# Feed-forward stage: the shared expert's second half is rescheduled around the routed-tile loop on the tensor, scalar, vector and sync engines

A Trainium2 kernel in raw Bass, reviewed for correctness before it was run.

## The reference

~~~python
import numpy as np
import jax
import jax.numpy as jnp
def _softmax(x, axis=-1):
    return jax.nn.softmax(x, axis=axis)
def _gelu(x):
    return jax.nn.gelu(x, approximate=True)
def _silu(x):
    return jax.nn.silu(x)
def _sigmoid(x):
    return jax.nn.sigmoid(x)
def _layernorm(x, axis=-1, eps=1e-05):
    m = jnp.mean(x, axis=axis, keepdims=True)
    v = jnp.var(x, axis=axis, keepdims=True)
    return (x - m) / jnp.sqrt(v + eps)
def _scatter_add(tgt, idx, src, axis=0):
    return tgt.at[idx].add(src)
def _segment_sum(src, seg, n):
    return jax.ops.segment_sum(src, seg, n)
kernel_name = 'mk_hybrid_d1_jaxref_r4_32e7fc'
def setup_inputs(seed: int=0):
    np.random.seed(seed)
    _w = jnp.asarray
    def _L0_attn_a_setup():
        import jax, jax.numpy as jnp
        import numpy as np
        B, S, D = (2, 512, 512)
        H, DH = (16, 128)
        key = jax.random.key(seed)
        k1, k2, k3 = jax.random.split(key, 3)
        x = jax.random.normal(k1, (B, S, D), dtype=jnp.float32)
        w_in = jax.random.normal(k2, (3 * H * DH, D), dtype=jnp.float32) * (1.0 / np.sqrt(D))
        w_out = jax.random.normal(k3, (D, H * DH), dtype=jnp.float32) * (1.0 / np.sqrt(H * DH))
        return {'x': x, 'w_in': w_in, 'w_out': w_out}
    _L0_attn_a_in = _L0_attn_a_setup()
    def _L0_attn_b_setup():
        import jax, jax.numpy as jnp
        import numpy as np
        B, S, D = (2, 512, 512)
        H = 16
        Q_LORA, KV_LORA = (384, 128)
        ROPE_DIM, NOPE_DIM, V_DIM = (64, 64, 128)
        Q_HEAD_DIM = NOPE_DIM + ROPE_DIM
        ROPE_THETA, ROPE_RATIO = (10000.0, 1.0)
        def _rope_tables(seq_len):
            half = ROPE_DIM // 2
            inv_freq = ROPE_RATIO / ROPE_THETA ** (jnp.arange(half, dtype=jnp.float32) * 2.0 / ROPE_DIM)
            freqs = jnp.arange(seq_len, dtype=jnp.float32)[:, None] * inv_freq[None, :]
            return (jnp.cos(freqs), jnp.sin(freqs))
        def _apply_rope(x, cos, sin):
            x_even = x[..., 0::2]
            x_odd = x[..., 1::2]
            r_even = x_even * cos - x_odd * sin
            r_odd = x_odd * cos + x_even * sin
            return jnp.stack([r_even, r_odd], axis=-1).reshape(x.shape)
        key = jax.random.key(seed)
        ks = jax.random.split(key, 6)
        std = 0.02
        return {'hidden_states': jax.random.normal(ks[0], (B, S, D), jnp.float32), 'Wqa': jax.random.normal(ks[1], (D, Q_LORA), jnp.float32) * std, 'Wqb': jax.random.normal(ks[2], (Q_LORA, H * Q_HEAD_DIM), jnp.float32) * std, 'Wkva': jax.random.normal(ks[3], (D, KV_LORA + ROPE_DIM), jnp.float32) * std, 'Wkvb': jax.random.normal(ks[4], (KV_LORA, H * (NOPE_DIM + V_DIM)), jnp.float32) * std, 'Wo': jax.random.normal(ks[5], (H * V_DIM, D), jnp.float32) * std}
    _L0_attn_b_in = _L0_attn_b_setup()
    def _L0_ffn_setup():
        import jax, jax.numpy as jnp
        import numpy as np
        K = 2
        def gelu(v):
            return jax.nn.gelu(v, approximate=False)
        key = jax.random.key(seed)
        ks = jax.random.split(key, 10)
        B, S, D, H, E = (4, 512, 512, 256, 8)
        SH = 2 * H
        u = lambda k_, shape, b: jax.random.uniform(k_, shape, jnp.float32, -b, b)
        return {'x': jax.random.normal(ks[0], (B, S, D), jnp.float32), 'gate_w': u(ks[1], (D, E), 1.0 / D), 'w1': u(ks[2], (E, D, H), 1.0 / D), 'b1': u(ks[3], (E, H), 1.0 / np.sqrt(D)), 'w2': u(ks[4], (E, H, D), 1.0 / H), 'b2': u(ks[5], (E, D), 1.0 / np.sqrt(H)), 'shared_w1': u(ks[6], (D, SH), 1.0 / D), 'shared_b1': u(ks[7], (SH,), 1.0 / np.sqrt(D)), 'shared_w2': u(ks[8], (SH, D), 1.0 / SH), 'shared_b2': u(ks[9], (D,), 1.0 / np.sqrt(SH))}
    _L0_ffn_in = _L0_ffn_setup()
    _d = {'L0_attn_a_x': _L0_attn_a_in['x'], 'L0_attn_a_w_in': _L0_attn_a_in['w_in'], 'L0_attn_a_w_out': _L0_attn_a_in['w_out'], 'L0_attn_b_Wqa': _L0_attn_b_in['Wqa'], 'L0_attn_b_Wqb': _L0_attn_b_in['Wqb'], 'L0_attn_b_Wkva': _L0_attn_b_in['Wkva'], 'L0_attn_b_Wkvb': _L0_attn_b_in['Wkvb'], 'L0_attn_b_Wo': _L0_attn_b_in['Wo'], 'L0_ffn_gate_w': _L0_ffn_in['gate_w'], 'L0_ffn_w1': _L0_ffn_in['w1'], 'L0_ffn_b1': _L0_ffn_in['b1'], 'L0_ffn_w2': _L0_ffn_in['w2'], 'L0_ffn_b2': _L0_ffn_in['b2'], 'L0_ffn_shared_w1': _L0_ffn_in['shared_w1'], 'L0_ffn_shared_b1': _L0_ffn_in['shared_b1'], 'L0_ffn_shared_w2': _L0_ffn_in['shared_w2'], 'L0_ffn_shared_b2': _L0_ffn_in['shared_b2']}
    _x0 = _d['L0_attn_a_x']
    _d['L0_attn_a_x'] = jax.random.normal(jax.random.fold_in(jax.random.key(seed), 1), (4, 512, 512), dtype=_x0.dtype)
    del _x0
    return _d
def reference(L0_attn_a_x, L0_attn_a_w_in, L0_attn_a_w_out, L0_attn_b_Wqa, L0_attn_b_Wqb, L0_attn_b_Wkva, L0_attn_b_Wkvb, L0_attn_b_Wo, L0_ffn_gate_w, L0_ffn_w1, L0_ffn_b1, L0_ffn_w2, L0_ffn_b2, L0_ffn_shared_w1, L0_ffn_shared_b1, L0_ffn_shared_w2, L0_ffn_shared_b2):
    def _L0_attn_a_ref(x, w_in, w_out):
        import jax, jax.numpy as jnp
        import numpy as np
        B, S, D = (2, 512, 512)
        H, DH = (16, 128)
        b, s, _ = x.shape
        projected = jnp.einsum('bsd,ed->bse', x, w_in)
        projected = projected.reshape(b, s, H, 3 * DH)
        q, k, v = jnp.split(projected, 3, axis=-1)
        scores = jnp.einsum('bqhd,bkhd->bhqk', q, k) * (1.0 / np.sqrt(DH))
        causal_mask = jnp.tril(jnp.ones((s, s), dtype=bool))
        scores = jnp.where(causal_mask, scores, jnp.float32(-jnp.inf))
        attn = jax.nn.softmax(scores, axis=-1)
        out = jnp.einsum('bhqk,bkhd->bqhd', attn, v)
        out = out.reshape(b, s, H * DH)
        return jnp.einsum('bse,de->bsd', out, w_out)
    def _L0_attn_b_ref(hidden_states, Wqa, Wqb, Wkva, Wkvb, Wo):
        import jax, jax.numpy as jnp
        import numpy as np
        B, S, D = (2, 512, 512)
        H = 16
        Q_LORA, KV_LORA = (384, 128)
        ROPE_DIM, NOPE_DIM, V_DIM = (64, 64, 128)
        Q_HEAD_DIM = NOPE_DIM + ROPE_DIM
        ROPE_THETA, ROPE_RATIO = (10000.0, 1.0)
        def _rope_tables(seq_len):
            half = ROPE_DIM // 2
            inv_freq = ROPE_RATIO / ROPE_THETA ** (jnp.arange(half, dtype=jnp.float32) * 2.0 / ROPE_DIM)
            freqs = jnp.arange(seq_len, dtype=jnp.float32)[:, None] * inv_freq[None, :]
            return (jnp.cos(freqs), jnp.sin(freqs))
        def _apply_rope(x, cos, sin):
            x_even = x[..., 0::2]
            x_odd = x[..., 1::2]
            r_even = x_even * cos - x_odd * sin
            r_odd = x_odd * cos + x_even * sin
            return jnp.stack([r_even, r_odd], axis=-1).reshape(x.shape)
        b, s, _ = hidden_states.shape
        scale = Q_HEAD_DIM ** (-0.5)
        q_latent = hidden_states @ Wqa
        q = (q_latent @ Wqb).reshape(b, s, H, Q_HEAD_DIM)
        q = jnp.transpose(q, (0, 2, 1, 3))
        q_nope, q_pe = (q[..., :NOPE_DIM], q[..., NOPE_DIM:])
        kv_comp = hidden_states @ Wkva
        c_kv, k_pe = (kv_comp[..., :KV_LORA], kv_comp[..., KV_LORA:])
        cos, sin = _rope_tables(s)
        q_pe = _apply_rope(q_pe, cos, sin)
        k_pe = _apply_rope(k_pe, cos, sin)
        kv = (c_kv @ Wkvb).reshape(b, s, H, NOPE_DIM + V_DIM)
        kv = jnp.transpose(kv, (0, 2, 1, 3))
        k_nope, v = (kv[..., :NOPE_DIM], kv[..., NOPE_DIM:])
        k_pe_b = jnp.broadcast_to(k_pe[:, None], (b, H, s, ROPE_DIM))
        q_full = jnp.concatenate([q_nope, q_pe], axis=-1)
        k_full = jnp.concatenate([k_nope, k_pe_b], axis=-1)
        scores = jnp.einsum('bhqd,bhkd->bhqk', q_full, k_full) * scale
        causal = jnp.tril(jnp.ones((s, s), dtype=bool))
        scores = jnp.where(causal[None, None], scores, jnp.finfo(scores.dtype).min)
        probs = jax.nn.softmax(scores, axis=-1)
        attn = jnp.einsum('bhqk,bhkd->bhqd', probs, v)
        out = jnp.transpose(attn, (0, 2, 1, 3)).reshape(b, s, H * V_DIM)
        return out @ Wo
    def _L0_ffn_ref(x, gate_w, w1, b1, w2, b2, shared_w1, shared_b1, shared_w2, shared_b2):
        import jax, jax.numpy as jnp
        import numpy as np
        K = 2
        def gelu(v):
            return jax.nn.gelu(v, approximate=False)
        B, S, D = x.shape
        E = gate_w.shape[1]
        xf = x.reshape(-1, D)
        logits = xf @ gate_w
        top_logits, top_idx = jax.lax.top_k(logits, K)
        top_gates = jax.nn.softmax(top_logits, axis=-1)
        gates = jnp.sum(jax.nn.one_hot(top_idx, E, dtype=xf.dtype) * top_gates[..., None], axis=1)
        h = gelu(jnp.einsum('nd,edh->neh', xf, w1) + b1)
        out_e = jnp.einsum('neh,ehd->ned', h, w2) + b2
        routed = jnp.einsum('ne,ned->nd', gates, out_e)
        shared = gelu(xf @ shared_w1 + shared_b1) @ shared_w2 + shared_b2
        return (routed + shared).reshape(B, S, D)
    x = L0_attn_a_x
    x = x + _L0_attn_a_ref(_layernorm(x, axis=-1), L0_attn_a_w_in, L0_attn_a_w_out)
    x = x + _L0_ffn_ref(_layernorm(x, axis=-1), L0_ffn_gate_w, L0_ffn_w1, L0_ffn_b1, L0_ffn_w2, L0_ffn_b2, L0_ffn_shared_w1, L0_ffn_shared_b1, L0_ffn_shared_w2, L0_ffn_shared_b2)
    x = x + _L0_attn_b_ref(_layernorm(x, axis=-1), L0_attn_b_Wqa, L0_attn_b_Wqb, L0_attn_b_Wkva, L0_attn_b_Wkvb, L0_attn_b_Wo)
    x = x + _L0_ffn_ref(_layernorm(x, axis=-1), L0_ffn_gate_w, L0_ffn_w1, L0_ffn_b1, L0_ffn_w2, L0_ffn_b2, L0_ffn_shared_w1, L0_ffn_shared_b1, L0_ffn_shared_w2, L0_ffn_shared_b2)
    return x
_drawn_inputs = setup_inputs
def setup_inputs(seed=0):
    import zlib
    import numpy as np
    out = dict(_drawn_inputs(seed))
    spreads = {}
    factors = {'L0_attn_b_Wqa': 8.0,
     'L0_attn_b_Wqb': 8.0,
     'L0_attn_b_Wkva': 3.727,
     'L0_attn_b_Wkvb': 3.785,
     'L0_attn_b_Wo': 3.716,
     'L0_ffn_w1': 8.0,
     'L0_ffn_b1': 8.0,
     'L0_ffn_w2': 8.0,
     'L0_ffn_shared_w1': 8.0,
     'L0_ffn_shared_b1': 8.0,
     'L0_ffn_shared_w2': 8.0}
    for name, (base, spread) in spreads.items():
        noise = np.random.default_rng([zlib.crc32(name.encode()), seed]).standard_normal(out[name].shape)
        drawn = base * np.exp(spread * noise) if base else spread * noise
        out[name] = jnp.asarray(drawn.astype(out[name].dtype))
    for name, factor in factors.items():
        out[name] = (out[name] * factor).astype(out[name].dtype)
    return out
~~~

## The kernel before

This version passed the check below.

Parts that the change does not touch are left out, as marked.

~~~python
from contextlib import ExitStack
import numpy as np
import concourse.bass as bass
from concourse import mybir
F32 = mybir.dt.float32
F32R = mybir.dt.float32r
BF16 = mybir.dt.bfloat16
I32 = mybir.dt.int32
U32 = mybir.dt.uint32
ALU = mybir.AluOpType
ACT = mybir.ActivationFunctionType
AX = mybir.AxisListType
P = 128
D = 512
KD = D // P
B = 4
S = 512
NT = S // P
H = 16
DH = 128
HALF = 64
QUARTER = 32
KQ = 3
E = 8
SHARED = 2
TOKENS = B * NT
CAP = B * S
TILES = B * S * 2 // P + E - 1
BLOCKS = E * (CAP // P) + 16
PIECES = 24
ROW = D + 16
STARTS = [0, 2 * NT, 3 * NT, TOKENS]
GROUPS = len(STARTS) - 1
GT = 2 * NT
WCOLS = 2 * (1024 + 1024)
SLOT = WCOLS + 264
HF = 256
KH = HF // P
SCALE = float(DH) ** -0.5
EPS = 1e-5
BIG = 1.0e30
FLT_MAX = 3.0e38
HI, LO = 0, 1
PT_MOV = [(0, 0, 512), (512, 128, 384), (1152, 256, 256), (896, 256, 256)]
PT_ZERO = 896
PT_COLS = 1408
S_AT = [0, 128, 384, 768]
S_COLS = 1280
# ... lines 49 to 64 left out
CONSTS = 7
# ... lines 66 to 79 left out
COUNT_SET = 9
# ... lines 81 to 144 left out
OPEN = -1
# ... lines 146 to 450 left out
def attend_vector(nc, dve, m, a, mla, first=nothing, mid=nothing, after=nothing):
# ... lines 452 to 465 left out
    def probs_lo(u):
        for g, (dst, n, src) in enumerate(((0, 512, 0), (512, 384, 1), (1024, 384, 2))):
            dve.wait_ge(a.pt_hi, 3 * u + g + 1)
            nc.vector.tensor_tensor(m.pt_lo[:, dst:dst + n], m.bank[src][:, 0:n],
                                    m.pt_hi[:, dst:dst + n].bitcast(F32), ALU.subtract).then_inc(a.pt_lo, 1)
    def rest(out, bank, hi, done):
        return nc.vector.tensor_tensor(out, bank, hi.bitcast(F32), ALU.subtract).then_inc(done, 1)
    def step(h, odd, b, n1, n2, new=True, mid=None, hook=nothing):
# ... lines 474 to 492 left out
        if new and not mla:
            dve.wait_ge(a.q_hi, s + 1)
            rest(m.q[LO][:, :], m.bank[3][:, :], m.q[HI][:, :], a.q_lo)
        hook(b, 0)
        if n1:
            probs_lo(u)
        if new:
            dve.wait_ge(a.k_hi, s + 1)
            if mla:
                rest(m.xT[LO][0:HALF, b, KQ, :], m.bank[4][0:HALF, :], m.xT[HI][0:HALF, b, KQ, :], a.k_lo)
                if b == 0:
                    dve.wait_ge(a.wo_hi, h + 1)
                    flat = m.bank[3][:, :].rearrange("p (a n) -> p a n", a=1)
                    rest(m.wo[LO][:, one(h % 2), :], flat, m.wo[HI][:, one(h % 2), :], a.wo_lo)
            else:
                rest(m.k[LO][:, :], m.bank[4][:, :], m.k[HI][:, :], a.k_lo)
            hook(b, 1)
            hook(b, 2)
        if n2:
            add_output(v, bv, (2, 3))
        if n1:
            dve.wait_ge(a.o_hi, u + 1)
            rest(m.o[LO][:, :], m.bank[5][:, :], m.o[HI][:, :], a.o_lo)
        if new and not mla and not odd:
            for half in range(2):
                dve.wait_ge(a.v_hi, pair_values(h, odd, b) - 2 + 2 * half)
                for other in range(2):
                    hi, lo = (values_part(part, half) for part in values_of(m, other, b))
                    rest(lo, values_bank(m, half, other), hi, a.v_lo)
        hook(b, 3)
    def steps(h, odd):
# ... lines 524 to 619 left out
PAIRS = H // 2
PAIR_PARTS = ((0, 512), (896, 1536), (512, 896), (896, 1536))
# ... lines 622 to 814 left out
def mla_vector(nc, dve, m, a, mid=nothing, late=nothing, after=nothing):
# ... lines 816 to 828 left out
    def probs_lo(u):
        for g, (dst, n, src) in enumerate(((0, 512, 0), (512, 384, 1), (1024, 384, 2))):
            dve.wait_ge(a.pt_hi, 3 * u + g + 1)
            nc.vector.tensor_tensor(m.pt_lo[:, dst:dst + n], m.bank[src][:, 0:n],
                                    m.pt_hi[:, dst:dst + n].bitcast(F32), ALU.subtract).then_inc(a.pt_lo, 1)
    def rest(out, bank, hi, done):
        return nc.vector.tensor_tensor(out, bank, hi.bitcast(F32), ALU.subtract).then_inc(done, 1)
    def step(p, b, odd, n1, n2, new=True, mid=None):
# ... lines 837 to 856 left out
        if new:
            dve.wait_ge(a.k_hi, s + 1)
            rest(m.xT[LO][0:HALF, b, KQ, :], m.bank[4][HALF * odd:HALF * odd + HALF, :], m.xT[HI][0:HALF, b, KQ, :], a.k_lo)
        if n2:
            add_output(v, bv, odd, (2, 3))
        if new and b == 0:
            dve.wait_ge(a.wo_hi, 2 * p + odd + 1)
            flat = m.bank[3][:, :].rearrange("p (a n) -> p a n", a=1)
            rest(m.wo[LO][:, one(odd), :], flat, m.wo[HI][:, one(odd), :], a.wo_lo)
        if n1:
            dve.wait_ge(a.o_hi, u + 1)
            rest(m.o[LO][:, :], m.bank[5][:, :], m.o[HI][:, :], a.o_lo)
    def steps(p):
        for b in range(B):
# ... lines 871 to 912 left out
def mla_sync(nc, sp, m, a, w_dram, wo_dram):
# ... lines 914 to 917 left out
    over_pairs(sp, pair)
def prepare_sync(sp, m, wr, ws, xs_d):
    blank = m.blank.rearrange("p (r d) -> p r d", r=1).to_broadcast([P, BLOCKS // PIECES, ROW])
    blanks = [t.rearrange("(h r p) d -> h p r d", p=P, h=PIECES) for t in xs_d]
    def prepare(j):
# ... lines 923 to 929 left out
        sp.wait_ge(m.prep_lo, 2 * j + 2)
        out = ws[one(j), :, :].rearrange("j p n -> p (j n)")
        sp.dma_start(out[:, 0:1024], m.prep_hi_t.bitcast(F32)).then_inc(m.prep_stored, 16)
        sp.dma_start(out[:, 1024:2048], m.raw_lo.bitcast(F32)).then_inc(m.prep_stored, 16)
# ... lines 934 to 957 left out
SMALL = 16 * 5
# ... lines 959 to 970 left out
LATENT_BANK = [0, 1, 2, 5, 6]
# ... lines 972 to 1058 left out
READ = 2
RANKED = 6
PICKED = 14
PLACED = 20
CHAIN = 20
# ... lines 1064 to 1126 left out
RAMP = slice(0, E)
REGION = slice(E, 2 * E)
STEPS16 = slice(2 * E, 2 * E + 16)
COUNT = slice(2 * E + 16, 2 * E + 16 + TILES)
TOKEN = slice(COUNT.stop, COUNT.stop + TOKENS)
PAD = slice(TOKEN.stop, TOKEN.stop + 2)
PADS = slice(PAD.stop, PAD.stop + TILES)
TABLE = PADS.stop
E_AT, R_AT, END_AT = 0, TILES, 2 * TILES
# ... lines 1136 to 1161 left out
TABLES = 12
TABLES_OUT = 3
Y_BANK = [2, 5, 6, 7]
HQ_SLOT = [0, 1, 0, 1, 0, 0, 1, 0]
HQ_BEFORE = [None, None, 0, 1, 2, 4, 3, 5]
T_BANK = [3, 4]
H_BANK = [2, 7]
OUT_BANK = [5, 6]
RING = 6
Y_RING = 3
# ... lines 1172 to 1175 left out
def ffn_tensor(nc, pe, m, n, f, g, rt, a, L, tail=nothing):
    r, s0 = 2 * L + 1, 2 * B * L
    i0 = TILES * L
    def up(v, b, j):
        s = s0 + v
        ge(pe, f.gelu_done, KH * s - KH + j + 1)
        w = (m.pt_hi, m.pt_lo) if v == B else m.w
        for k in range(KD):
            if v in (0, B + 1) and j == 0 and k == 0:
                pe.wait_ge(f.w1_in, 32 * (SHARED * L + v // B + 1))
            if v == B and j == 0 and k == 0:
                pe.wait_ge(f.w1b_in, 32 * (L + 1))
            at = slice(k * HF + j * P, k * HF + j * P + P)
            last = product(nc, m.bank[j][:, :], w[HI][:, at], w[LO][:, at],
                           m.xT[HI][:, b, k, :], m.xT[LO][:, b, k, :], k == 0, k == KD - 1)
        last.then_inc(f.up_done, 1)
    def down(v, tiles, placed=0):
        s = s0 + v
        if tiles[0] == 0:
            pe.wait_ge(f.h_lo, KH * (s + 1))
            if v == 0:
                pe.wait_ge(f.w2_in, 32 * (L + 1))
# ... lines 1198 to 1200 left out
        for t in tiles:
            if t == 3 and placed:
                pe.wait_ge(g.placed, GROUPS * L + placed)
            ge(pe, f.y_added, NT * s - NT + t + 1)
            for k in range(KH):
                at = slice(t * P, t * P + P)
                last = product(nc, m.bank[Y_BANK[t]][:, :], m.hq[HI][:, HQ_SLOT[v], k, at], m.hq[LO][:, HQ_SLOT[v], k, at],
                               w[HI][:, k, :], w[LO][:, k, :], k == 0, k == KH - 1)
            last.then_inc(f.y_done, 1)
    def norm_tile(b, t):
# ... lines 1211 to 1214 left out
        ge(pe, g.lt_out, B * L + b)
        for k in range(KD):
            for part in (HI, LO):
                last = nc.tensor.matmul(m.bank[3][0:2 * E, :], m.gw[:, k, :], m.xT[part][:, b, k, :],
                                        start=k == 0 and part == HI, stop=k == KD - 1 and part == LO)
        last.then_inc(g.lt_done, 1)
    def turn_logits(b):
        pe.wait_ge(g.lt_out, B * L + b + 1)
        if b == 3:
            pe.wait_ge(g.chain, CHAIN * (GROUPS * L + 1) + READ)
        for t in range(NT):
            col = t * 2 * E
            last = nc.tensor.transpose(turned_logits(m, b)[:, col:col + 2 * E], m.lt[b % 2][:, t * P:t * P + P],
                                       m.ident[0:2 * E, 0:2 * E])
        last.then_inc(g.logits_done, 1)
    def rank(q):
        pe.wait_ge(g.chain, CHAIN * (GROUPS * L + q) + PICKED)
        if q == 1:
            pe.wait_ge(f.y_added, NT * (s0 + 2))
        n, picked = group(q)[0], m.picked[q > 0]
        nc.tensor.matmul(m.bank[7][:, 0:(n + 1) * E], m.tri16[:, :], picked[:, :, :].rearrange("p n e -> p (n e)"),
                         start=True, stop=False)
        for j in range(1, n + 1):
            last = nc.tensor.matmul(m.bank[7][:, j * E:n * E + E], m.ones16[:, :],
                                    picked[:, 0:n + 1 - j, :].rearrange("p n e -> p (n e)"),
                                    start=False, stop=j == n)
        last.then_inc(g.rank_done, 1)
    def turn(i):
        pe.wait_ge(rt.xs_loaded[i % RING], ring_count(RING, L, i))
        if i == 0:
            pe.wait_ge(g.placed, GROUPS * (L + 1))
        ge(pe, rt.xs_lo, i0 + i - 1)
        for k in range(KD):
            last = nc.tensor.transpose(m.bank[T_BANK[i % 2]][:, k * P:k * P + P], m.xs[i % RING][:, k * P:k * P + P],
                                       m.ident[:, :])
        last.then_inc(rt.turned, 1)
    def expert_of(i):
        return pe.value_load(m.tab[0:1, E_AT + i:E_AT + i + 1], min_val=0, max_val=E - 1)
    def input_for(i):
        pe.wait_ge(rt.xs_lo, i0 + i + 1)
        ge(pe, rt.biased, i0 + i - 1)
        if i < 2:
            pe.wait_ge(f.gelu_done, KH * (s0 + B + 1))
    def slot_for(expert):
        pe.wait_ge(rt.w_ready, 64 * expert + 64 * (E * L + 1))
        return m.slots[:, bass.ds(expert % 2, 1), :].rearrange("p a n -> p (a n)")
    def route_up(i, slot):
        out = m.bank[i % 2][:, 0:HF]
        for k in range(KD):
            at, w = slice(k * P, k * P + P), slot[:, k * HF:k * HF + HF]
            wl = slot[:, 1024 + k * HF:1024 + k * HF + HF]
            last = product(nc, out, m.xsT[HI][i % 2][:, at], m.xsT[LO][i % 2][:, at], w, wl, k == 0, k == KD - 1)
        last.then_inc(rt.up_done, 1)
    def shared_added(bank):
        pe.wait_ge(f.y_added, NT * (s0 + B) + Y_BANK.index(bank) + 1)
    def turn_hidden(i):
        pe.wait_ge(rt.gelu_done, i0 + i + 1)
        ge(pe, rt.h_lo, i0 + i - 1)
        if i < 2:
            shared_added(H_BANK[i % 2])
        for k in range(KH):
            last = nc.tensor.transpose(m.bank[H_BANK[i % 2]][:, k * P:k * P + P], m.hs[:, i % 2, k * P:k * P + P],
                                       m.ident[:, :])
        last.then_inc(rt.h_turned, 1)
    def route_down(i, slot, more=False):
        expert = None
        pe.wait_ge(rt.h_lo, i0 + i + 1)
        ge(pe, rt.y_out, i0 + i - 1)
        if i < 2:
            shared_added(OUT_BANK[i % 2])
        for k in range(KH):
            at = slice(k * P, k * P + P)
            w = slot[:, 2048 + k * D:2048 + k * D + D]
            wl = slot[:, 3072 + k * D:3072 + k * D + D]
            out, h_hi, h_lo = m.bank[OUT_BANK[i % 2]][:, :], m.hT[HI][:, i % 2, at], m.hT[LO][:, i % 2, at]
            nc.tensor.matmul(out, h_hi, w, start=k == 0, stop=False)
            nc.tensor.matmul(out, h_hi, wl, start=False, stop=False)
            if more and k == 0:
                expert = expert_of(i + 2)
            if more and k == KH - 1:
                input_for(i + 2)
            last = nc.tensor.matmul(out, h_lo, w, start=False, stop=k == KH - 1)
        last.then_inc(rt.y_done, 1)
        return expert
    ready(1)
    pe.wait_ge(m.gw_split, 2)
    pe.wait_ge(m.count_set, COUNT_SET)
    logits(0)
    up(0, 0, 0)
    pe.wait_ge(a.y_added, NT * B * H)
    turn_logits(0)
    logits(1)
    up(0, 0, 1)
    turn_logits(1)
    norm_tile(2, 0)
    up(1, 1, 0)
    norm_tile(2, 1)
    norm_tile(2, 2)
    up(1, 1, 1)
    norm_tile(2, 3)
    rank(0)
    down(0, (0, 1))
    ready(2)
    logits(2)
    down(0, (2, 3), placed=1)
    turn_logits(2)
    pe.wait_ge(f.gelu_done, KH * (s0 + 2))
    norm_tile(3, 0)
    norm_tile(3, 1)
    down(1, (0, 1))
    norm_tile(3, 2)
    norm_tile(3, 3)
    down(1, (2, 3))
    ready(3)
    logits(3)
    up(2, 2, 0)
    turn_logits(3)
    rank(1)
    up(2, 2, 1)
    up(3, 3, 0)
    pe.wait_ge(g.placed, GROUPS * L + 2)
    rank(2)
    up(3, 3, 1)
    down(2, (0, 1, 2, 3), placed=3)
    up(B, 0, 0)
    up(B, 0, 1)
    down(3, (0, 1, 2, 3))
    turn(0)
    turn(1)
    down(B, (0, 1))
    pe.wait_ge(rt.tables_out, TABLES_OUT * (L + 1))
    input_for(0)
    before, slot, coming = None, slot_for(expert_of(0)), None
    for i in range(TILES):
        route_up(i, slot)
        if i + 2 < TILES:
            turn(i + 2)
        if i:
            expert = route_down(i - 1, before, i + 1 < TILES)
        else:
            down(B, (2, 3))
            expert = expert_of(1)
            input_for(1)
        if i + 1 < TILES:
            coming = slot_for(expert)
        turn_hidden(i)
        before, slot = slot, coming
    up(B + 1, 1, 0)
    route_down(TILES - 1, before)
    up(B + 1, 1, 1)
    up(B + 2, 2, 0)
    up(B + 2, 2, 1)
    pe.wait_ge(rt.y_out, i0 + TILES)
    down(B + 1, (0, 1, 2, 3))
    up(B + 3, 3, 0)
    up(B + 3, 3, 1)
    down(B + 2, (0, 1, 2, 3))
    down(B + 3, (0, 1))
    tail(0, (0, 1))
    down(B + 3, (2,))
    tail(0, (2,))
    down(B + 3, (3,))
    tail(0, (3,))
def ffn_scalar(nc, act, m, n, f, g, rt, a, L, xs_d, root=nothing, tail=nothing):
    r, s0 = 2 * L + 1, 2 * B * L
    i0 = TILES * L
    def hidden(v, j):
        s, slot = s0 + v, HQ_SLOT[v]
        act.wait_ge(f.up_done, KH * s + j + 1)
        ge(act, f.h_lo, KH * s - KH + j + 1)
        if v == B + 1 and j == 0:
            act.wait_ge(rt.h_turned, i0 + TILES)
        nc.scalar.activation(m.hid[:, j, :], m.bank[j][:, :], ACT.Gelu,
                             bias=m.b1[:, v // B, j:j + 1]).then_inc(f.gelu_done, 1)
        act.wait_ge(f.gelu_done, KH * s + j + 1)
        if j == 0 and HQ_BEFORE[v] is not None:
            act.wait_ge(f.y_done, NT * (s0 + HQ_BEFORE[v] + 1))
        if j == 0 and v == B + 2:
            for i in range(TILES - Y_RING, TILES):
                act.wait_ge(rt.y_stored[i % Y_RING], ring_count(Y_RING, L, i))
        nc.scalar.activation(m.hq[HI][:, slot, j, :], m.hid[:, j, :], ACT.Copy).then_inc(f.h_hi, 1)
    def norm_tile(b, t):
        norm_tile_scalar(nc, act, m, n, r, b, t)
    def logits(b):
        act.wait_ge(g.lt_done, B * L + b + 1)
        ge(act, g.logits_done, B * L + b - 1)
        nc.scalar.activation(m.lt[b % 2], m.bank[3][0:2 * E, :], ACT.Copy).then_inc(g.lt_out, 1)
    def tag(q):
        act.wait_ge(g.chain, CHAIN * (GROUPS * L + q) + RANKED)
        n, at = group(q)
        first = STARTS[q] % GT
        nc.scalar.activation(m.rows[q > 0][:, first:first + n, D:ROW], m.meta[:, at, :], ACT.Copy).then_inc(g.tagged, 1)
    def input_hi(i):
        act.wait_ge(rt.turned, i0 + i + 1)
        ge(act, rt.up_done, i0 + i - 1)
        nc.scalar.activation(m.xsT[HI][i % 2], m.bank[T_BANK[i % 2]][:, :], ACT.Copy).then_inc(rt.xs_hi, 1)
    def load(i):
        act.wait_ge(rt.turned, i0 + i - RING + 1)
        act.wait_ge(rt.marked, 2 * (i0 + i - RING + 1))
        block = act.value_load(m.tab[0:1, R_AT + i:R_AT + i + 1], min_val=0, max_val=BLOCKS - 1)
        load_rows(act, m, rt, xs_d, i, block)
    def gelu(i):
        act.wait_ge(rt.biased, i0 + i + 1)
        nc.scalar.activation(m.hs[:, i % 2, :], m.hs[:, i % 2, :], ACT.Gelu).then_inc(rt.gelu_done, 1)
    def hidden_hi(i):
        act.wait_ge(rt.h_turned, i0 + i + 1)
        ge(act, rt.y_done, i0 + i - 1)
        nc.scalar.activation(m.hT[HI][:, i % 2, :], m.bank[H_BANK[i % 2]][:, 0:HF], ACT.Copy).then_inc(rt.h_hi, 1)
    logits(0)
    norm_root_scalar(nc, act, m, n, r, 2)
    hidden(0, 0)
    logits(1)
    hidden(0, 1)
    norm_root_scalar(nc, act, m, n, r, 3)
    norm_tile(2, 0)
    act.wait_ge(a.y_done, NT * B * H)
    hidden(1, 0)
    norm_tile(2, 1)
    norm_tile(2, 2)
    tag(0)
    hidden(1, 1)
    norm_tile(2, 3)
    logits(2)
    norm_tile(3, 0)
    norm_tile(3, 1)
    norm_tile(3, 2)
    norm_tile(3, 3)
    logits(3)
    tag(1)
    hidden(2, 0)
    hidden(2, 1)
    tag(2)
    hidden(3, 0)
    hidden(3, 1)
    hidden(B, 0)
    hidden(B, 1)
    act.wait_ge(f.h_lo, KH * (s0 + B + 1))
    act.wait_ge(f.y_done, NT * (s0 + B))
    act.wait_ge(rt.tables_out, TABLES_OUT * (L + 1))
    input_hi(0)
    input_hi(1)
    load(RING)
    for i in range(TILES):
        gelu(i)
        if i + 2 < TILES:
            input_hi(i + 2)
        if i + 1 + RING < TILES:
            load(i + 1 + RING)
        if i == 3:
            act.wait_ge(g.gated, 4 * L + 1)
            nc.scalar.activation(m.gap_exp[:, :], m.gap[:, :], ACT.Exp).then_inc(g.exp_done, 1)
        hidden_hi(i)
    for v in range(B + 1, 2 * B):
        hidden(v, 0)
        hidden(v, 1)
    root(0)
    tail(0)
    for b in range(1, B if L else 3):
        scale_scalar(nc, act, m, rt, g, L, b)
def ffn_vector(nc, dve, m, n, f, g, rt, a, L, stats=nothing, start=nothing, tail=nothing):
    r, s0 = 2 * L + 1, 2 * B * L
    i0 = TILES * L
    def rest(v, j):
        slot = HQ_SLOT[v]
        dve.wait_ge(f.h_hi, KH * (s0 + v) + j + 1)
        nc.vector.tensor_tensor(m.hq[LO][:, slot, j, :], m.hid[:, j, :], m.hq[HI][:, slot, j, :].bitcast(F32),
                                ALU.subtract).then_inc(f.h_lo, 1)
    def add(v, tiles=range(NT)):
        b = v % B
        if v < B and b < 2:
            dve.wait_ge(rt.restaged, GT * L + NT * (b + 1))
        for t in tiles:
            dve.wait_ge(f.y_done, NT * (s0 + v) + t + 1)
            xt = m.x[:, b * NT + t, :]
            nc.vector.tensor_tensor(xt, m.bank[Y_BANK[t]][:, :], xt, ALU.add).then_inc(f.y_added, 1)
    def norm_tile(b, t):
        norm_tile_vector(nc, dve, m, n, r, b, t)
    def input_lo(i):
        dve.wait_ge(rt.xs_hi, i0 + i + 1)
        nc.vector.tensor_tensor(m.xsT[LO][i % 2], m.bank[T_BANK[i % 2]][:, :], m.xsT[HI][i % 2].bitcast(F32),
                                ALU.subtract).then_inc(rt.xs_lo, 1)
    def mark(i):
        rows = m.xs[i % RING]
        nc.vector.tensor_scalar(m.first[:, i % 2:i % 2 + 1], rows[:, D + 1:D + 2], m.esc[:, i:i + 1], -float(B * S),
                                ALU.is_equal, ALU.mult).then_inc(rt.marked, 1)
        dve.wait_ge(rt.marked, 2 * (i0 + i) + 1)
        nc.vector.scalar_tensor_tensor(out=m.ids[:, i % IDS:i % IDS + 1], in0=m.first[:, i % 2:i % 2 + 1],
                                       scalar=rows[:, D:D + 1], in1=m.table[:, PADS.start + i:PADS.start + i + 1],
                                       op0=ALU.add, op1=ALU.min).then_inc(rt.marked, 1)
    def hidden_lo(i):
        dve.wait_ge(rt.h_hi, i0 + i + 1)
        nc.vector.tensor_tensor(m.hT[LO][:, i % 2, :], m.bank[H_BANK[i % 2]][:, 0:HF],
                                m.hT[HI][:, i % 2, :].bitcast(F32), ALU.subtract).then_inc(rt.h_lo, 1)
    def bias(i, expert):
        dve.wait_ge(rt.up_done, i0 + i + 1)
        ge(dve, rt.h_turned, i0 + i - 1)
        nc.vector.tensor_tensor(m.hs[:, i % 2, :], m.bank[i % 2][:, 0:HF],
# ... lines 1512 to 1517 left out
        nc.vector.tensor_tensor(m.yb[i % Y_RING], m.bank[OUT_BANK[i % 2]][:, :],
                                m.b2[:, bass.ds(expert % 2, 1), :].rearrange("p a n -> p (a n)"),
                                ALU.add).then_inc(rt.y_out, 1)
    norm_stats_vector(nc, dve, m, n, r, 2)
    dve.wait_ge(a.av_done, B * H)
    if not L:
        dve.wait_ge(m.prep_stored, 32 * PIECES)
        dve.wait_ge(m.filled, 32 * PIECES)
        dve.wait_ge(m.bias_stored, 16)
    norm_start_vector(nc, dve, m, n, r, 2)
    rest(0, 0)
    rest(0, 1)
    norm_stats_vector(nc, dve, m, n, r, 3)
    norm_tile(2, 0)
    norm_tile(2, 1)
    pick_vector(nc, dve, m, g, L, 0)
    rest(1, 0)
    norm_tile(2, 2)
    rest(1, 1)
    norm_tile(2, 3)
    place_vector(nc, dve, m, g, L, 0)
    norm_start_vector(nc, dve, m, n, r, 3)
    add(0)
    norm_tile(3, 0)
    norm_tile(3, 1)
    add(1, (0, 1))
    norm_tile(3, 2)
    norm_tile(3, 3)
    pick_vector(nc, dve, m, g, L, 1)
    add(1, (2, 3))
    place_vector(nc, dve, m, g, L, 1)
    rest(2, 0)
    pick_vector(nc, dve, m, g, L, 2)
    rest(2, 1)
    place_vector(nc, dve, m, g, L, 2)
    tables_vector(nc, dve, m, rt, L)
    rest(3, 0)
    rest(3, 1)
    add(2)
    rest(B, 0)
    rest(B, 1)
    add(3)
    dve.wait_ge(rt.tables_out, TABLES_OUT * (L + 1))
    input_lo(0)
    mark(0)
    input_lo(1)
    mark(1)
    add(B, (0, 1))
    before = None
    for i in range(TILES):
        expert = dve.value_load(m.tab[0:1, E_AT + i:E_AT + i + 1], min_val=0, max_val=E - 1)
        bias(i, expert)
        if i + 2 < TILES:
            input_lo(i + 2)
            mark(i + 2)
        if i:
            output(i - 1, before)
        else:
            add(B, (2, 3))
        if i == 3:
            gate_vector(nc, dve, m, g, L)
        hidden_lo(i)
        before = expert
    output(TILES - 1, before)
    rest(B + 1, 0)
    rest(B + 1, 1)
    rest(B + 2, 0)
    rest(B + 2, 1)
    add(B + 1)
    combine_vector(nc, dve, m, rt, L, 0)
    rest(B + 3, 0)
    rest(B + 3, 1)
    stats(0)
    start(0)
    add(B + 2)
    tail(0, (0, 1))
    if not L:
        add(B + 3, (0, 1))
        tail(0, (2,))
        add(B + 3, (2,))
        tail(0, (3,))
        add(B + 3, (3,))
    if L:
        gather_vector(nc, dve, m, f, rt, L, 1)
        gather_vector(nc, dve, m, f, rt, L, 2)
        add(B + 3)
        gather_vector(nc, dve, m, f, rt, L, 3)
def combine_vector(nc, dve, m, rt, L, b):
    dve.wait_ge(rt.ys_in[b], YS_LOADS[b] * (L + 1))
    for t in range(NT):
        i = NT * b + t
        c = TOKENS * L + i
        xt = m.x[:, i, :]
        for k in range(2):
            if k:
                dve.wait_ge(rt.combined, 2 * c + 1)
            nc.vector.scalar_tensor_tensor(out=xt, in0=m.ys[L][b][k][t], scalar=m.g12[:, k, i:i + 1],
                                           in1=xt, op0=ALU.mult, op1=ALU.add).then_inc(rt.combined, 1)
    dve.wait_ge(rt.combined, 2 * (TOKENS * L + NT * (b + 1)))
def scale_scalar(nc, act, m, rt, g, L, b):
    act.wait_ge(g.gated, 4 * (L + 1))
    act.wait_ge(rt.ys_in[b], YS_LOADS[b] * (L + 1))
    for t in range(NT):
        i = NT * b + t
        for k in range(2):
            y = m.ys[L][b][k][t]
            nc.scalar.activation(y, y, ACT.Copy, scale=m.g12[:, k, i:i + 1]).then_inc(rt.scaled, 1)
def sum_gpsimd(nc, pool, m, rt, L, b):
    for t in range(NT):
        c = (TOKENS - NT) * L + NT * (b - 1) + t
        pool.wait_ge(rt.scaled, 2 * c + 2)
# ... lines 1629 to 1638 left out
YS_LOADS = [32, 32, 128, 32]
IDS = 8
# ... lines 1641 to 1675 left out
def load_rows(eng, m, rt, xs_d, i, block):
    rows = xs_d.rearrange("(r p) d -> r p d", p=P)[bass.ds(block, 1), :, :].rearrange("r p d -> p (r d)")
    eng.dma_start(m.xs[i % RING], rows).then_inc(rt.xs_loaded[i % RING], 16)
def load_split(sp, ws, piece, at, dst, sem):
    for part in (HI, LO):
        src = ws[piece, :, 1024 * part + at.start:1024 * part + at.stop]
        sp.dma_start(dst[part].bitcast(F32), src).then_inc(sem, 16)
def ffn_sync(nc, sp, m, n, f, g, rt, a, L, ws, b1r, bs, xs_d, ys_d, between=nothing, after=nothing):
    r, s0, i0 = 2 * L + 1, 2 * B * L, TILES * L
    whole = slice(0, 1024)
    def load_up(e):
        s = e % 2
        sp.dma_start(m.slots[:, s, 0:2048].bitcast(F32), ws[2 * e, :, :]).then_inc(rt.w_ready, 16)
    def load_down(e):
        s = e % 2
        sp.dma_start(m.slots[:, s, 2048:WCOLS].bitcast(F32), ws[2 * e + 1, :, :]).then_inc(rt.w_ready, 16)
    def load_bias(e):
        sp.dma_start(m.b1s[:, e % 2, WCOLS:WCOLS + HF], b1r[e:e + 1, :].to_broadcast([P, HF])).then_inc(rt.w_ready, 16)
        sp.dma_start(m.b2[:, e % 2, :], bs[e:e + 1, :].to_broadcast([P, D])).then_inc(rt.w_ready, 16)
    def load_slot(e):
        load_up(e)
        load_down(e)
        load_bias(e)
    def load_output(b):
        rows = ys_d[0:2 * B * S, :].rearrange("(k b p t) d -> k b p t d", k=2, b=B, t=NT)
        for k in range(2):
            for dst, tiles in m.ys_parts[L][b][k]:
                sp.dma_start(dst, rows[k, b, :, tiles, :]).then_inc(rt.ys_in[b], 16)
    sp.wait_ge(m.prep_stored, 32 * PIECES)
    sp.wait_ge(a.w_lo, 2 * H)
    sp.wait_ge(a.wo_lo, H)
    load_split(sp, ws, 2 * E + 3, whole, [t[:, :] for t in m.wob_flat], f.w2b_in)
    sp.wait_ge(a.proj_done, a.projections * B * H)
    load_split(sp, ws, 2 * E, whole, [t[:, 0:1024] for t in m.w], f.w1_in)
    sp.wait_ge(a.y_done, NT * B * H)
    load_split(sp, ws, 2 * E + 1, whole, m.wo1, f.w2_in)
    sp.wait_ge(a.av_done, B * H)
    load_split(sp, ws, 2 * E + 2, whole, (m.pt_hi[:, 0:1024], m.pt_lo[:, 0:1024]), f.w1b_in)
    sp.wait_ge(m.bias_stored, 16)
    if L:
        sp.wait_ge(rt.w_ready, 64 * E)
    sp.wait_ge(rt.scattered[0], 32 * GT * (L + 1))
    load_slot(0)
    sp.wait_ge(rt.tables_out, TABLES_OUT * (L + 1))
    sp.wait_ge(rt.scattered[1], 32 * GT * (L + 1))
    for i in range(RING):
        if i == 2:
            sp.wait_ge(f.up_done, KH * (s0 + B + 1))
        block = sp.value_load(m.tab[0:1, R_AT + i:R_AT + i + 1], min_val=0, max_val=BLOCKS - 1)
        load_rows(sp, m, rt, xs_d, i, block)
    sp.wait_ge(rt.w_ready, 64 * (E * L + 1))
    load_slot(1)
    load_split(sp, ws, 2 * E + 2, whole, [t[:, 0:1024] for t in m.w], f.w1_in)
    sp.wait_ge(f.y_done, NT * (s0 + B))
    between()
    for e in range(2, E):
        end = sp.value_load(m.tab[0:1, END_AT + e - 2:END_AT + e - 1], min_val=1, max_val=TILES)
        sp.wait_ge(rt.w_ready, 64 * (E * L + e))
        sp.wait_ge(rt.up_done, end + i0)
        load_up(e)
        sp.wait_ge(rt.y_done, end + i0)
        load_down(e)
        sp.wait_ge(rt.y_out, end + i0)
        load_bias(e)
    for i in range(TILES - Y_RING, TILES):
        sp.wait_ge(rt.y_stored[i % Y_RING], ring_count(Y_RING, L, i))
    for b in range(B if L else B - 1):
        load_output(b)
    if L == 0:
        sp.wait_ge(f.up_done, KH * (s0 + 2 * B))
        after()
        sp.wait_ge(f.y_done, NT * (s0 + 2 * B))
        load_output(B - 1)
class NormSems:
    def __init__(self, sem):
        self.stats_done = sem("stats_done")
        self.moments_done = sem("moments_done")
        self.var_done = sem("var_done")
        self.root_done = sem("root_done")
        self.newton = sem("newton")
        self.normed = sem("normed")
        self.turned = sem("turned")
        self.xt_hi = sem("xt_hi")
        self.xt_lo = sem("xt_lo")
class AttendSems:
    def __init__(self, sem, mla):
        self.w_loaded = sem("w_loaded")
        self.wo_loaded = sem("wo_loaded")
        self.w_hi = sem("w_hi")
        self.w_lo = sem("w_lo")
        self.wo_hi = sem("wo_hi")
        self.wo_lo = sem("wo_lo")
        self.proj_done = sem("proj_done")
        self.q_hi = sem("q_hi")
        self.q_lo = sem("q_lo")
# ... lines 1771 to 1823 left out
class RouteSems:
    def __init__(self, sem):
# ... lines 1826 to 1834 left out
        self.xs_lo = sem("xs_lo")
        self.up_done = sem("up_done")
        self.biased = sem("biased")
        self.gelu_done = sem("gelu_done")
        self.h_turned = sem("h_turned")
        self.h_hi = sem("h_hi")
# ... lines 1841 to 1848 left out
class ExpertSems:
    def __init__(self, sem):
        self.w1_in = sem("w1_in")
        self.w1b_in = sem("w1b_in")
        self.w2_in = sem("w2_in")
        self.w2b_in = sem("w2b_in")
        self.up_done = sem("up_done")
        self.gelu_done = sem("gelu_done")
        self.h_hi = sem("h_hi")
        self.h_lo = sem("h_lo")
# ... lines 1859 to 1862 left out
def program(nc, x_in, wa, wva, woa, wb, wob, rope, gate, b1, wr, b1r, b2r, b2s, table, out):
    with ExitStack() as ctx:
        def sb(name, shape, dt=F32):
            return ctx.enter_context(nc.sbuf_tensor(name, shape, dt))
# ... lines 1867 to 1877 left out
        def named(prefix):
            return lambda name: ctx.enter_context(nc.semaphore(f"{prefix}_{name}"))
# ... lines 1880 to 1888 left out
        m.wo1 = [w[:, :, :].rearrange("p a n -> p (a n)") for w in m.wo]
        m.hq = pair("hq", [P, 2, KH, S])
        m.q = [t[:, 0, 0, :] for t in m.hq]
        m.k = [t[:, 0, 1, :] for t in m.hq]
        m.v = [t[:, 1, 0, :] for t in m.hq]
        m.o = [t[:, 1, 1, :] for t in m.hq]
        m.s = sb("s", [P, S_COLS])
        m.hid = m.s[:, 0:KH * S].rearrange("p (k n) -> p k n", k=KH)
        m.xn = plain("xn", [P, 2, D])
        m.pt_hi = rounded("pt_hi", [P, PT_COLS])
# ... lines 1899 to 1918 left out
        m.gw = sb("gw", [P, KD, 2 * E], F32R)
        m.b1 = sb("b1", [P, SHARED, KH])
        m.bias = sb("bias", [P, KH])
        m.b2 = sb("b2", [P, 2, D])
        m.vw_raw = m.ctok[:, 2:4, :]
# ... lines 1924 to 1935 left out
        m.wob_flat = [full("w2b_hi", "wo_raw", slice(0, 1024), F32R), full("w2b_lo", "w_raw", slice(0, 1024), F32R)]
        m.wob = [t[:, :].rearrange("p (k n) -> p k n", k=KH) for t in m.wob_flat]
        arrived = [full(f"arrived{i}", "arena", slice(i * SLOT, i * SLOT + 4096))[:, :].rearrange("p (k t n) -> p k t n", k=2, t=NT)
                   for i in range(2)]
# ... lines 1940 to 1969 left out
        m.bank = [ctx.enter_context(nc.psum_tensor(f"bank{i}", [P, 512], F32)) for i in range(8)]
        m.const_set = ctx.enter_context(nc.semaphore("const_set"))
        x_loaded = [ctx.enter_context(nc.semaphore(f"x_loaded{b}")) for b in range(B)]
        x0_loaded = [ctx.enter_context(nc.semaphore(f"x0_loaded{t}")) for t in range(NT)]
        small_loaded, m.gw_split, m.b2_summed, stored, m.bias_stored, m.rope_loaded, m.rezeroed = (
            ctx.enter_context(nc.semaphore(n)) for n in ("small_loaded", "gw_split", "b2_summed", "stored", "bias_stored", "rope_loaded", "rezeroed"))
        m.zeros_set, m.count_set, m.raw_loaded, m.prep_hi, m.prep_lo, m.prep_stored, m.filled = (
            ctx.enter_context(nc.semaphore(n)) for n in ("zeros_set", "count_set", "raw_loaded", "prep_hi", "prep_lo", "prep_stored", "filled"))
        ws, bs, ys_d = (nc.dram_tensor(n, shape, F32, kind="Internal").ap() for n, shape in (
            ("split_w", (PIECES, P, 2048)), ("sum_b2", (E, D)), ("routed_y", (2 * B * S + TILES * P, D))))
        xs_d = [nc.dram_tensor(f"sorted_x{i}", (BLOCKS * P, ROW), F32, kind="Internal").ap() for i in range(2)]
# ... lines 1981 to 1987 left out
        def _(sp):
# ... lines 1989 to 2006 left out
            def load_wkva():
                first = slice(512, 1024)
                load_split(sp, ws, 2 * E + 5, first, [t[:, 0:512] for t in m.wo1], lat.w_in)
                load_split(sp, ws, 2 * E + 6, slice(0, 256), [t[:, 512:768] for t in m.wo1], lat.w_in)
            def load_wqa():
                load_split(sp, ws, 2 * E + 4, slice(0, 1024), [t[:, 0:1024] for t in m.w], lat.w_in)
                load_split(sp, ws, 2 * E + 5, slice(0, 512), [t[:, 1024:1536] for t in m.w], lat.w_in)
            attend_sync(nc, sp, m, a1, False, wa, woa, wva, prepare_sync(sp, m, wr, ws, xs_d), store_biases)
            ffn_sync(nc, sp, m, n, f, g, rt, a1, 0, ws, b1r, bs, xs_d[0], ys_d, load_wkva, load_wqa)
            sp.wait_ge(rt.combined, 4 * NT)
            sp.dma_start(m.rope[HALF:P, 0, :], rope[0, :, :]).then_inc(m.rope_loaded, 16)
            sp.dma_start(m.rope[HALF:P, 1, :], rope[1, :, :]).then_inc(m.rope_loaded, 16)
            load_pair(sp, m, a2, wb, wob, 0)
            mla_sync(nc, sp, m, a2, wb, wob)
            ffn_sync(nc, sp, m, n, f, g, rt, a2, 1, ws, b1r, bs, xs_d[1], ys_d)
            for b in range(B - 1):
                sp.wait_ge(rt.combined, 2 * (TOKENS + NT * (b + 1)))
# ... lines 2024 to 2165 left out
def kernel(**inputs):
# ... lines 2167 to 2189 left out
    def down_rows(w):
        return w.reshape(-1, KH, P, D).transpose(0, 2, 1, 3).reshape(-1, P, KH * D)
    b1 = sb1.reshape(SHARED, KH, P).transpose(2, 0, 1)
    shared = np.stack([up_rows(sw1.reshape(D, 2, HF).transpose(1, 0, 2)), down_rows(sw2.reshape(2, HF, D))], axis=1).reshape(2 * SHARED, P, 1024)
    experts = np.stack([up_rows(arr("L0_ffn_w1")), down_rows(arr("L0_ffn_w2"))], axis=1).reshape(2 * E, P, 1024)
# ... lines 2195 to 2213 left out
    args = [nc.dram_tensor("dram_" + k, v.shape, mybir.dt.from_np(v.dtype), kind="ExternalInput").ap() for k, v in arrays.items()]
    args.append(nc.dram_tensor("dram_out", (B, S, D), F32, kind="ExternalOutput").ap())
# ... lines 2216 to 2219 left out
~~~

## The change

The change finishes the shared expert's second half for batch 0, and computes its up-projection and GELU for batch 1, before the loop over routed tiles starts. `down(B, ...)` is issued whole. `up(B + 1, 1, 0)` and `up(B + 1, 1, 1)` then run while the first routed tiles are turned and split, so the tensor engine has work during that wait and less remains after the loop. The second-half weights are loaded into `m.w` as soon as the first-half up-projections are done. The waits that guard `m.hid` and banks 0 and 1 move by one batch to match.

~~~diff
--- before.py
+++ after.py
@@ -1253,9 +1253,9 @@
     def input_for(i):
         pe.wait_ge(rt.xs_lo, i0 + i + 1)
         ge(pe, rt.biased, i0 + i - 1)
         if i < 2:
-            pe.wait_ge(f.gelu_done, KH * (s0 + B + 1))
+            pe.wait_ge(f.gelu_done, KH * (s0 + B + 2))
     def slot_for(expert):
         pe.wait_ge(rt.w_ready, 64 * expert + 64 * (E * L + 1))
         return m.slots[:, bass.ds(expert % 2, 1), :].rearrange("p a n -> p (a n)")
     def route_up(i, slot):
@@ -1338,11 +1338,13 @@
     down(2, (0, 1, 2, 3), placed=3)
     up(B, 0, 0)
     up(B, 0, 1)
     down(3, (0, 1, 2, 3))
+    down(B, (0, 1, 2, 3))
     turn(0)
     turn(1)
-    down(B, (0, 1))
+    up(B + 1, 1, 0)
+    up(B + 1, 1, 1)
     pe.wait_ge(rt.tables_out, TABLES_OUT * (L + 1))
     input_for(0)
     before, slot, coming = None, slot_for(expert_of(0)), None
     for i in range(TILES):
@@ -1351,19 +1353,16 @@
             turn(i + 2)
         if i:
             expert = route_down(i - 1, before, i + 1 < TILES)
         else:
-            down(B, (2, 3))
             expert = expert_of(1)
             input_for(1)
         if i + 1 < TILES:
             coming = slot_for(expert)
         turn_hidden(i)
         before, slot = slot, coming
-    up(B + 1, 1, 0)
+    up(B + 2, 2, 0)
     route_down(TILES - 1, before)
-    up(B + 1, 1, 1)
-    up(B + 2, 2, 0)
     up(B + 2, 2, 1)
     pe.wait_ge(rt.y_out, i0 + TILES)
     down(B + 1, (0, 1, 2, 3))
     up(B + 3, 3, 0)
@@ -1381,9 +1380,9 @@
     def hidden(v, j):
         s, slot = s0 + v, HQ_SLOT[v]
         act.wait_ge(f.up_done, KH * s + j + 1)
         ge(act, f.h_lo, KH * s - KH + j + 1)
-        if v == B + 1 and j == 0:
+        if v == B + 2 and j == 0:
             act.wait_ge(rt.h_turned, i0 + TILES)
         nc.scalar.activation(m.hid[:, j, :], m.bank[j][:, :], ACT.Gelu,
                              bias=m.b1[:, v // B, j:j + 1]).then_inc(f.gelu_done, 1)
         act.wait_ge(f.gelu_done, KH * s + j + 1)
@@ -1453,8 +1452,10 @@
     act.wait_ge(rt.tables_out, TABLES_OUT * (L + 1))
     input_hi(0)
     input_hi(1)
     load(RING)
+    hidden(B + 1, 0)
+    hidden(B + 1, 1)
     for i in range(TILES):
         gelu(i)
         if i + 2 < TILES:
             input_hi(i + 2)
@@ -1463,9 +1464,9 @@
         if i == 3:
             act.wait_ge(g.gated, 4 * L + 1)
             nc.scalar.activation(m.gap_exp[:, :], m.gap[:, :], ACT.Exp).then_inc(g.exp_done, 1)
         hidden_hi(i)
-    for v in range(B + 1, 2 * B):
+    for v in range(B + 2, 2 * B):
         hidden(v, 0)
         hidden(v, 1)
     root(0)
     tail(0)
@@ -1556,14 +1557,16 @@
     add(2)
     rest(B, 0)
     rest(B, 1)
     add(3)
+    add(B)
     dve.wait_ge(rt.tables_out, TABLES_OUT * (L + 1))
     input_lo(0)
     mark(0)
     input_lo(1)
     mark(1)
-    add(B, (0, 1))
+    rest(B + 1, 0)
+    rest(B + 1, 1)
     before = None
     for i in range(TILES):
         expert = dve.value_load(m.tab[0:1, E_AT + i:E_AT + i + 1], min_val=0, max_val=E - 1)
         bias(i, expert)
@@ -1571,20 +1574,16 @@
             input_lo(i + 2)
             mark(i + 2)
         if i:
             output(i - 1, before)
-        else:
-            add(B, (2, 3))
         if i == 3:
             gate_vector(nc, dve, m, g, L)
         hidden_lo(i)
         before = expert
     output(TILES - 1, before)
-    rest(B + 1, 0)
-    rest(B + 1, 1)
+    add(B + 1)
     rest(B + 2, 0)
     rest(B + 2, 1)
-    add(B + 1)
     combine_vector(nc, dve, m, rt, L, 0)
     rest(B + 3, 0)
     rest(B + 3, 1)
     stats(0)
@@ -1715,8 +1714,10 @@
     if L:
         sp.wait_ge(rt.w_ready, 64 * E)
     sp.wait_ge(rt.scattered[0], 32 * GT * (L + 1))
     load_slot(0)
+    sp.wait_ge(f.up_done, KH * (s0 + B))
+    load_split(sp, ws, 2 * E + 2, whole, [t[:, 0:1024] for t in m.w], f.w1_in)
     sp.wait_ge(rt.tables_out, TABLES_OUT * (L + 1))
     sp.wait_ge(rt.scattered[1], 32 * GT * (L + 1))
     for i in range(RING):
         if i == 2:
@@ -1724,9 +1725,8 @@
         block = sp.value_load(m.tab[0:1, R_AT + i:R_AT + i + 1], min_val=0, max_val=BLOCKS - 1)
         load_rows(sp, m, rt, xs_d, i, block)
     sp.wait_ge(rt.w_ready, 64 * (E * L + 1))
     load_slot(1)
-    load_split(sp, ws, 2 * E + 2, whole, [t[:, 0:1024] for t in m.w], f.w1_in)
     sp.wait_ge(f.y_done, NT * (s0 + B))
     between()
     for e in range(2, E):
         end = sp.value_load(m.tab[0:1, END_AT + e - 2:END_AT + e - 1], min_val=1, max_val=TILES)
~~~

## The check

The check is the build for the chip, then a run in the instruction-level simulator with its race detector on. The run must end, and the outputs must be finite and agree with the reference within bounds. The ways it can end:

A. it passes
B. a data race: two accesses to the same memory (SBUF, PSUM or DRAM) that nothing orders, a PSUM bank conflict among them
C. a semaphore race: a wait that different increments can meet, or an increment or clear that is not ordered with a wait and can change what the wait sees
D. deadlock or hang: instructions wait on each other for ever, whether the build finds the cycle, the simulator stops, or the run times out
E. NaN or inf turns up in an output or on the way
F. wrong values: finite, but they differ from the reference by more than the check allows
G. a read of memory that was never written or still holds another tile's data, or an access out of bounds
H. the build refuses the kernel: no space, an operand or instruction that the hardware rules do not allow, or a check of the builder such as low-precision accumulation
I. the chip stops the program with an error

## The review, before the run

Constants: KH=2, NT=4, B=4, TILES=39, so the last routed tile is 38. The order in which `f.up_done`, `f.gelu_done`, `f.h_hi`, `f.h_lo`, `f.y_done` and `f.y_added` are raised is unchanged (v = 0..7). Their timing against the `rt` semaphores moves.

**`m.w`.** Its first-half readers are `up(0)` to `up(3)`; `up(B)` reads `pt_hi`/`pt_lo`. The new load sits behind `sp.wait_ge(f.up_done, KH * (s0 + B))`, which is the last matmul of `up(3,3,1)`. The reader waits for `f.w1_in` at 32*(2L+2). The first-half wait, 32*(2L+1), was passed in `up(0)` before the second load could be issued, so no other increment can meet it.

**Banks 0 and 1.** `up(B+1)` waits for the GELU of `up(B)` in the same bank. `input_for(0)` and `input_for(1)` now wait for `KH * (s0 + B + 2)`, so both GELUs of B+1 have read their banks before `route_up` writes them. After the loop, `up(B+2,2,0)` and `up(B+2,2,1)` find their GELU waits already met. What protects them is `turn_hidden(38)`, which waited for `rt.gelu_done` and so for `bias(38)` and `bias(37)`.

**Banks 2, 5, 6, 7.** `down(B)` waits for `add(3)` tile by tile. `turn_hidden` and `route_down` for i<2 still call `shared_added`, which `add(B)` meets before the loop. `down(B+1)` follows `rt.y_out` at i0+39. Its `h_lo` and `y_added` counts are met by `rest(B+1)` and `add(B)`.

**`hq` slot 0.** It holds B, then B+1. `HQ_BEFORE[5]` is 4, so the copy waits for all of `down(B)`. B+1 now stays in the slot through the whole loop, so nothing routed may live there. In the old code `hidden(B+1,0)` wrote this slot while `route_down(38)` and the last stores could still run, with no wait on them. That rules out `hT` and `yb`. The old `input_hi(0)` ran before `down(B)` read the slot, which rules out `xsT`.

**`hid`.** This deserves the least trust. The old wait for `rt.h_turned` before `hidden(B+1,0)` says that a routed buffer shares `m.s`, most naturally `hs`. With `hs` the new order holds. `rest(B+1,1)` follows both copies through `h_hi`, and `bias(0)` comes later on the same vector queue. That is a write after a read in program order, not the same-engine read after write that the Trainium skill's VectorE page warns about.

If `xsT[HI]` shared `hid`, the new `hidden(B+1)` would overwrite tiles 0 and 1 after `input_hi`. The old `act.wait_ge(f.h_lo, ...)` ahead of `input_hi(0)` leaves that possible, because the definition of `xsT` is not shown. `h_turned` is the exact release point for `hs`; for `xsT`, `rt.up_done` would have been the natural one.

**`hq` slot 1.** `hidden(B+2,0)` now carries both the `h_turned` wait and the `y_stored` waits before it copies into the slot.

**Deadlock.**
- PE `down(B)` needs `rest(B)` and `add(3)`; both precede `add(B)` on the vector queue.
- `turn(0)` and `turn(1)` need the xs loads. SP issues these after a wait that only `up(3)` must meet, and `up(3)` needs nothing later from SP.
- `load(RING)` needs `mark(0)`, which precedes `rest(B+1)`.
- `rest(B+1)` needs `hidden(B+1)`, which needs `up(B+1)`; none of these waits for the loop.
- After the loop, `add(B+1)` before `rest(B+2)` is safe: `down(B+1)` needs neither `rest(B+2)` nor `hidden(B+2)`. `up(B+3)` needs only the GELU of B+2, and the copy of B+3 needs `down(B+1)`.

**Other points.** `xT[:, 1]` was kept to the end before, so an earlier read is safe. The xs tiles from the third on still wait for `up(B)`. Each residual tile receives the same additions in the same order. No shape, dtype or allocation changes.

Chances: A 74%, B 13%, C 2%, D 3%, E 1%, F 5%, G 1%, H 1%, I 0%.

Forecast: A

## The result

The version failed with a data race.

~~~text
RaceCondition: Single-core race (core 0)
WRITE(s) without proper synchronization with prior op READ(s) which is DVE instruction #1635, but this WRITE is only synchronized with DVE instructions through #1633.
Prior Instruction I-7312 : DVE TensorTensor wait:S[expert_h_hi]>=11 out=[dt.float32r@hq_lo_set:[[2048, 128], [1, 512]]] in=[dt.float32@s_set:[[1280, 128], [1, 512]], dt.float32@hq_hi_set:[[2048, 128], [1, 512]]] op=AluOpType.subtract  update:S[expert_h_lo]++1
Current Instruction I-7325 : DVE TensorTensor out=[dt.float32@s_set:[[1280, 128], [1, 256]]] in=[dt.float32@bank0_set:[[512, 128], [1, 256]], dt.float32@b1s_49_set:R[DVE_tmp_7334][[8720, 128], [1, 256]]] op=AluOpType.add  update:S[route_biased]++1
~~~

## The repair

A later version passed the same check. Against the failing version:

~~~diff
--- before.py
+++ after.py
@@ -1560,18 +1560,19 @@
     add(3)
     add(B)
     dve.wait_ge(rt.tables_out, TABLES_OUT * (L + 1))
     input_lo(0)
     mark(0)
     input_lo(1)
     mark(1)
     rest(B + 1, 0)
     rest(B + 1, 1)
+    dve.wait_ge(f.h_lo, KH * (s0 + B + 2))
     before = None
     for i in range(TILES):
         expert = dve.value_load(m.tab[0:1, E_AT + i:E_AT + i + 1], min_val=0, max_val=E - 1)
         bias(i, expert)
         if i + 2 < TILES:
             input_lo(i + 2)
             mark(i + 2)
         if i:
             output(i - 1, before)
~~~

## Why

**What raced.** The prior instruction waits for `expert_h_hi` >= 11, subtracts and raises `expert_h_lo`, so it is a `rest(v, j)` of `ffn_vector`. The wait there is `KH * (s0 + v) + j + 1`. With KH=2, only L=0, v=5, j=0 gives 11, so it is `rest(B + 1, 0)`, which reads `m.hid[:, 0, :]`, the first 512 columns of `m.s`. The current instruction adds a `b1s` row to `bank0`, writes 256 columns of `s_set` and raises `route_biased`, so it is `bias(i, expert)` with even i. `m.hs` therefore lies in `m.s`, over columns that the `rest` reads.

**Which trip.** It is `bias(0)`. `bias(2)` waits for `route_up(2)`. That follows `input_for(2)`, which waits for `input_lo(2)`, a vector instruction issued after both new `rest` calls. Its order would therefore reach past #1635.

**What orders the two.** Both are on the vector engine, but the detector does not accept queue order. It wants an explicit drain between the two, or the writer to have waited, directly or through another engine, for the completion of the reader or of a later compute instruction in the reader's queue.
- `bias(0)` waits for `rt.up_done` >= 1, raised by `route_up(0)`.
- Before that, the tensor engine had waited for `rt.xs_lo` >= 1 (`input_lo(0)`) and `f.gelu_done` >= 12 (the GELUs of B+1). The scalar engine's GELU of (B+1, 1) had waited for `f.h_lo` no further than 10, the `rest` calls of B.
- The vector engine had last waited for an instruction of its own in `mark(1)`: `dve.wait_ge(rt.marked, 2 * (i0 + i) + 1)`, for the first of that call's two instructions.

The queue then holds the second `mark(1)` instruction, `rest(B + 1, 0)`, `rest(B + 1, 1)` and `bias(0)`. If the `rest` is #1635, the second `mark(1)` instruction is #1634 and the first is #1633. This is exactly "only synchronized with DVE instructions through #1633". Nobody waits for `f.h_lo` 11 or 12 before `bias(0)`.

**Why the earlier version passed.** There the last `rest` calls before the loop were those of B. `down(B, (0, 1))` ran before `route_up(0)` and contains `pe.wait_ge(f.h_lo, KH * (s + 1))`, which is 10 for B. The wait of `bias(0)` on `rt.up_done` therefore carried the completion of `rest(B, 0)` and `rest(B, 1)` with it. The scalar engine's `act.wait_ge(f.h_lo, KH * (s0 + B + 1))` ahead of `input_hi(0)` carried it too, through `input_lo(0)`; that wait still stands in the new version, at B's count. The change moved `rest(B + 1, ...)` ahead of the loop but left `down(B + 1, ...)`, which holds the matching `h_lo` wait, after it. The indirect order was lost.

**The repair.** The only changed line is `dve.wait_ge(f.h_lo, KH * (s0 + B + 2))`, after the two `rest` calls and before the loop. For L=0 it is 12. Each v adds two and v=0..5 have run, so the count is met exactly when both `rest` calls of B+1 have completed. For L=1 it is 28, which is 16 from the first layer plus 12. Only the vector engine's own `rest` raises this semaphore in the code printed, so no other increment can meet it. The `rest` calls need nothing from the loop, so no hang follows. Every later `bias` comes after the wait in the same queue.

It supplies the missing order and does not hide the access. The moved `m.w` load, the `input_for` count, the `h_turned` and `y_stored` placement and the move of `down(B, ...)` stand unchanged in the version that passed.

**Not settled.** The offset of `m.hs` inside `m.s` is not printed, and the detector stopped at its first finding. Whether `rest(B + 1, 1)` also overlapped a routed buffer is not shown; the added wait covers both calls for the vector instructions after it.

## On a chip

Nothing shown settles it. The Trainium skill's VectorE page measures stale data for a same-engine read after write with no semaphore between two consecutive instructions, and says one intervening vector instruction removes it; here the hazard is a write after a read, and `rest(B + 1, 1)` stands between the two, so harm looks unlikely. If the write did overtake the read, part of `m.hq[LO]` for batch 1 would be computed from routed values: finite, wrong numbers and no error, which is an inference from the code.

## The review in hindsight

The review found the place. It named `hid` as deserving the least trust, guessed that `hs` shares `m.s`, and saw that `bias(0)` follows `rest(B+1,1)` on the vector queue. It then closed the suspicion with the wrong step: "That is a write after a read in program order, not the same-engine read after write that the Trainium skill's VectorE page warns about."

This assumes that the detector takes program order on one engine as order for a write after a read. The VectorE page's measurement concerns what a chip returned, not what the check accepts, and no line was offered to support the assumption.

The kernel gave a warning. `mark` and `combine_vector` make the vector engine wait on semaphores that it raises itself. That is for reads after writes, but it shows queue order not being relied on.

The deciding step was to ask who waits for `f.h_lo` 12 before `bias(0)`. Following `rt.up_done` back through `route_up(0)` gives `xs_lo` 1 and `gelu_done` 12 and no `h_lo` of B+1. The same trace in the earlier version finds `h_lo` 10 inside `down(B, (0, 1))`.

The rest of the review (`m.w`, the banks, the `hq` slots, deadlock) agrees with the repaired run, which passed with those lines unchanged. The other suspicion, `xsT` sharing `hid`, did not come up in either run.

## What to carry to other kernels

When an instruction is moved earlier, check the overwriting of its inputs as well as its outputs, even when reader and writer sit on the same engine. Between two vector instructions this detector asks for a completed wait or an explicit drain, not queue order. The wait that protected the old order may sit inside a consumer on another engine, as `f.h_lo` did inside `down`. If the producer moves past a loop and that consumer does not, trace the writer's waits back with real counts and add a direct wait where the reader's count no longer appears.
